# A change to a kernel

A Trainium2 kernel in Tile for eight cores. Each change is traced through the code before it is run; then its result is given, and at the end why.

## The inputs

From the reference program:

~~~python
kernel_name = 'mk_recurrent_d1_jaxref_r8_866521'
~~~

The reference program's inputs, by name, type and shape, before any split over the cores:

~~~text
L0_attn_x: bfloat16 [4, 1024, 128]
L0_attn_w_qkv: bfloat16 [384, 128]
L0_attn_b_qkv: bfloat16 [384]
L0_attn_w_lepe: bfloat16 [128, 1, 3]
L0_attn_b_lepe: bfloat16 [128]
L0_ffn_g_shared: bfloat16 [128]
L0_ffn_W1_s: bfloat16 [2, 128, 512]
L0_ffn_b1_s: bfloat16 [2, 512]
L0_ffn_W2_s: bfloat16 [2, 512, 128]
L0_ffn_b2_s: bfloat16 [2, 128]
L0_ffn_g_routed: bfloat16 [128]
L0_ffn_W1_r: bfloat16 [8, 128, 512]
L0_ffn_b1_r: bfloat16 [8, 512]
L0_ffn_W2_r: bfloat16 [8, 512, 128]
L0_ffn_b2_r: bfloat16 [8, 128]
L0_ffn_centroids: bfloat16 [128, 8]
~~~

## The kernel

This version passes the check below.

~~~python
import numpy as np
import ml_dtypes
from contextlib import ExitStack
from concourse import bass, mybir
AF = mybir.ActivationFunctionType
ALU = mybir.AluOpType
AX = mybir.AxisListType
F32 = mybir.dt.float32
BF16 = mybir.dt.bfloat16
I32 = mybir.dt.int32
C = 128
NK = 8
NQ = 4
NH = 16
NG = 4
NR = 8
CAP = 64
SHIFT = 75.0
CAP_MAX = CAP + 0.5
RS_MAX = 2.5e30
AVW = 5
def input_shard_spec():
    return {"L0_attn_x": (("core_a", "core_b"), None, None)}
def _tables():
    n = np.arange(1024, dtype=np.float32)[:, None]
    div = np.exp(np.arange(0, 8, 2, dtype=np.float32) * (-np.log(10000.0) / 8)).astype(np.float32)
    ang = (n * div).astype(np.float32)
    sin, cos = np.sin(ang), np.cos(ang)
    cs = np.repeat(cos, 2, axis=1)
    sn = np.repeat(sin, 2, axis=1)
    sn[:, 0::2] *= -1.0
    tok = np.arange(128)[:, None] * 4 + np.arange(4)[None, :]
    out = np.zeros((2, 128, 194), np.float32)
    ind = np.zeros((2, 3, 512), ml_dtypes.bfloat16)
    for h in range(2):
        order = np.concatenate([tok + 512 * h, tok + 512 * (1 - h)], axis=1)
        kc, ks = cs[order], sn[order]
        out[h, :, 0:64] = kc.reshape(128, 64)
        out[h, :, 64:128] = ks.reshape(128, 64)
        sc = np.float32(1.0 / np.sqrt(8.0))
        out[h, :, 128:160] = (kc[:, :4] * sc).reshape(128, 32)
        out[h, :, 160:192] = (ks[:, :4] * sc).reshape(128, 32)
        out[h, :, 192] = float(h == 1)
        out[h, :, 193] = float(h == 0)
        own = (tok + 512 * h).T.reshape(512)
        ind[h, 0] = own != 0
        ind[h, 1] = own != 1023
        ind[h, 2] = 1.0
    con = np.concatenate([np.eye(128), np.triu(np.ones((128, 128)), 1), np.tile(np.arange(1, CAP + 1), (128, 1))], axis=1)
    return out, ind, con.astype(ml_dtypes.bfloat16)
def kernel(tc, ins, outs):
    nc = tc.nc
    x = ins["L0_attn_x"]
    out = outs[0]
    tab_np, ind_np, con_np = _tables()
    tab_d = nc.inline_tensor(tab_np, name="rope_tab")
    ind_d = nc.inline_tensor(ind_np, name="lepe_ind")
    con_d = nc.inline_tensor(con_np, name="const_tab")
    def after(a, b):
        tc.add_manual_dep(a.ins, b.ins.name, mybir.DependencyInfo(mybir.DependencyClass.NoSync, mybir.DependencyReason.DATA), reason="order")
    def order(*insts):
        for a, b in zip(insts[1:], insts):
            after(a, b)
    pid = nc.sync.partition_id()
    half = pid % 2
    oth = 1 - half
    es = ExitStack()
    with es:
        P = es.enter_context(tc.sbuf_pool(name="const", bufs=1))
        W2 = es.enter_context(tc.sbuf_pool(name="work", bufs=2))
        PP = es.enter_context(tc.sbuf_pool(name="pp", bufs=6))
        PS = es.enter_context(tc.psum_pool(name="ps", bufs=3))
        PA = es.enter_context(tc.psum_pool(name="pa", bufs=1))
        def sbank(shape, dt, name):
            return PS.tile(shape, dt, name=name, tag="s")
        def abank(shape, dt, name):
            return PA.tile(shape, dt, name=name, tag="a")
        def mbank(shape, dt, name):
            return PA.tile(shape, dt, name=name, tag="m")
        x_sb = P.tile([128, NK, C], BF16, name="x_sb")
        xf = x[0, :, :]
        nc.sync.dma_start(out=x_sb[:, 0:4, :], in_=xf[bass.ds(half * 512, 512), :].rearrange("(p t) c -> p t c", t=4))
        nc.sync.dma_start(out=x_sb[:, 4:8, :], in_=xf[bass.ds(oth * 512, 512), :].rearrange("(p t) c -> p t c", t=4))
        con = P.tile([128, 256 + CAP], BF16, name="con")
        nc.scalar.dma_start(out=con[:], in_=con_d[:, :])
        ident, tri, iota = con[:, 0:128], con[:, 128:256], con[:, 256:256 + CAP]
        wq_sb = P.tile([128, 3, C], BF16, name="wq_sb")
        nc.scalar.dma_start(out=wq_sb[:], in_=ins["L0_attn_w_qkv"][:, :].rearrange("(s p) c -> p s c", p=128))
        brow = P.tile([128, 256], BF16, name="brow")
        nc.vector.memset(brow[:], 0.0)
        nc.scalar.dma_start(out=brow[0:1, :], in_=ins["L0_attn_b_qkv"][0:256].unsqueeze(0))
        cent = P.tile([128, 8], BF16, name="cent")
        nc.scalar.dma_start(out=cent[:], in_=ins["L0_ffn_centroids"][:, :])
        vrow = P.tile([42, C], BF16, name="vrow")
        nc.scalar.dma_start(out=vrow[0:8, :], in_=ins["L0_ffn_b1_s"][:, :].rearrange("e (k h) -> (e k) h", h=128))
        nc.scalar.dma_start(out=vrow[40:41, :], in_=ins["L0_ffn_g_shared"][:].unsqueeze(0))
        nc.sync.dma_start(out=vrow[41:42, :], in_=ins["L0_ffn_g_routed"][:].unsqueeze(0))
        nc.sync.dma_start(out=vrow[8:40, :], in_=ins["L0_ffn_b1_r"][:, :].rearrange("e (k h) -> (e k) h", h=128))
        w1 = P.tile([128, 10, 512], BF16, name="w1")
        w2 = P.tile([128, 10, 4, C], BF16, name="w2")
        nc.sync.dma_start(out=w1[:, 0:2, :], in_=ins["L0_ffn_W1_s"][:, :, :].rearrange("e c h -> c e h"))
        tab = P.tile([128, 194], F32, name="tab")
        nc.sync.dma_start(out=tab[:], in_=tab_d[bass.ds(half, 1), :, :].rearrange("o p f -> (o p) f"))
        nc.sync.dma_start(out=w1[:, 2:6, :], in_=ins["L0_ffn_W1_r"][0:4, :, :].rearrange("e c h -> c e h"))
        nc.sync.dma_start(out=w1[:, 6:10, :], in_=ins["L0_ffn_W1_r"][4:8, :, :].rearrange("e c h -> c e h"))
        lrow = P.tile([128, 5], BF16, name="lrow")
        nc.sync.dma_start(out=lrow[:, 0:3], in_=ins["L0_attn_w_lepe"][:, 0, :])
        nc.sync.dma_start(out=lrow[:, 3:4], in_=ins["L0_attn_b_lepe"][:].unsqueeze(1))
        nc.sync.dma_start(out=lrow[:, 4:5], in_=ins["L0_attn_b_qkv"][256:384].unsqueeze(1))
        nc.sync.dma_start(out=w2[:, 0:2, :, :], in_=ins["L0_ffn_W2_s"][:, :, :].rearrange("e (k h) c -> h e k c", h=128))
        nc.sync.dma_start(out=w2[:, 2:10, :, :], in_=ins["L0_ffn_W2_r"][:, :, :].rearrange("e (k h) c -> h e k c", h=128))
        b2 = P.tile([128, C], BF16, name="b2")
        nc.gpsimd.memset(b2[:], 0.0)
        nc.sync.dma_start(out=b2[0:8, :], in_=ins["L0_ffn_b2_r"][:, :])
        nc.sync.dma_start(out=b2[8:10, :], in_=ins["L0_ffn_b2_s"][:, :])
        indt = P.tile([128, 512], BF16, name="indt")
        nc.gpsimd.memset(indt[:], 0.0)
        nc.sync.dma_start(out=indt[0:3, :], in_=ind_d[bass.ds(half, 1), :, :].rearrange("o p f -> (o p) f"))
        nc.scalar.preload_act_table_set("natural_log_exp_and_others")
        ones0 = P.tile([128, 128], BF16, name="ones0")
        nc.vector.memset(ones0[:], 0.0)
        nc.vector.memset(ones0[0:1, :], 1.0)
        ones = P.tile([128, 128], BF16, name="ones")
        nc.vector.memset(ones[:], 1.0)
        kaug = [P.tile([128, NK, 4, 32], BF16, name=f"kaug{g}") for g in range(NG)]
        qaug = [P.tile([128, NQ, 4, 32], BF16, name=f"qaug{g}") for g in range(NG)]
        kT = [P.tile([128, NK, C], BF16, name=f"kT{g}") for g in range(NG)]
        qT = [P.tile([128, 4, 512], BF16, name=f"qT{g}") for g in range(NG)]
        sel = P.tile([128, NQ, NR, 128], BF16, name="sel")
        vaug = P.tile([128, NK, NH + AVW - 1, 9], BF16, name="vaug")
        gate = P.tile([128, NQ, 16], BF16, name="gate")
        gT = P.tile([128, NQ, C], BF16, name="gT")
        def zero(eng, ap):
            eng.memset(ap.bitcast(F32), 0.0)
        zero(nc.vector, sel[:].rearrange("p t e s -> p (t e s)"))
        zero(nc.vector, qT[0][:].rearrange("p h q -> p (h q)"))
        for g in range(NG):
            nc.gpsimd.memset(qaug[g][:, :, :, 24:32], 0.0)
            nc.gpsimd.memset(kaug[g][:, :, :, 24:32], 1.0)
        nc.gpsimd.memset(gate[:], 1.0)
        nc.gpsimd.memset(vaug[:, :, 0:NH, 8:9], 1.0)
        nc.gpsimd.memset(vaug[:, :, NH:, :], 0.0)
        nc.gpsimd.memset(gT[:], 0.0)
        xT_ps = abank([128, NQ, C], BF16, "xT_ps")
        for t in range(NQ):
            nc.tensor.transpose(xT_ps[:, t, :], x_sb[:, t, :], ident)
        xT = P.tile([128, NQ, C], BF16, name="xT")
        nc.scalar.copy(xT[:], xT_ps[:])
        wt_ps = mbank([128, 3, C], BF16, "wt_ps")
        for s in range(3):
            nc.tensor.transpose(wt_ps[:, s, :], wq_sb[:, s, :], ident)
        wT = P.tile([128, 384], BF16, name="wT")
        nc.scalar.copy(wT[:], wt_ps[:].rearrange("p s c -> p (s c)"))
        k_ps = sbank([128, NK, C], F32, "k_ps")
        q_ps = sbank([128, NQ, C], F32, "q_ps")
        for b in range(2):
            nc.tensor.matmul(k_ps[:, 4 * b:4 * b + 4, :], lhsT=ones0[:], rhs=brow[:, 128:256].unsqueeze(1).to_broadcast([128, 4, 128]), start=True, stop=False, skip_group_check=True)
        nc.tensor.matmul(q_ps[:], lhsT=ones0[:], rhs=brow[:, 0:128].unsqueeze(1).to_broadcast([128, 4, 128]), start=True, stop=False, skip_group_check=True)
        eps2 = float(np.finfo(np.float32).eps)
        st = P.tile([128, NK, 6], F32, name="st")
        sa = P.tile([128, 12], F32, name="sa")
        sd = P.tile([128, NK], F32, name="sd")
        sv = P.tile([128, NK], F32, name="sv")
        lnv = P.tile([128, 12], F32, name="lnv")
        r = P.tile([128, 12], F32, name="r")
        nb = P.tile([128, 12], F32, name="nb")
        xn = P.tile([128, NK, C], BF16, name="xn")
        xr = P.tile([128, NQ, C], BF16, name="xr")
        xnT = P.tile([128, NK, C], BF16, name="xnT")
        xrS = P.tile([128, NQ, C], BF16, name="xrS")
        for t in range(NK):
            nc.vector.bn_stats(out=st[:, t, :], in_=x_sb[:, t, :])
        nc.vector.tensor_tensor(out=sd[:], in0=st[:, :, 1], in1=st[:, :, 4], op=ALU.subtract)
        nc.vector.tensor_tensor(out=sv[:], in0=st[:, :, 2], in1=st[:, :, 5], op=ALU.add)
        nc.vector.scalar_tensor_tensor(out=sd[:], in0=sd[:], scalar=32.0, in1=sd[:], op0=ALU.mult, op1=ALU.mult)
        nc.vector.tensor_tensor(out=sa[:, 0:8], in0=st[:, :, 1], in1=st[:, :, 4], op=ALU.add)
        nc.vector.tensor_tensor(out=sv[:], in0=sd[:], in1=sv[:], op=ALU.add)
        nc.vector.tensor_scalar(out=lnv[:, 0:8], in0=sv[:], scalar1=1.0 / 128, scalar2=1e-5, op0=ALU.mult, op1=ALU.add)
        nc.vector.tensor_scalar(out=lnv[:, 8:12], in0=sv[:, 0:4], scalar1=(1.0 + eps2) / 128, scalar2=1e-5 * eps2, op0=ALU.mult, op1=ALU.add)
        nc.vector.tensor_copy(sa[:, 8:12], sa[:, 0:4])
        nc.scalar.activation(lnv[:], lnv[:], AF.Ln)
        nc.scalar.activation(r[:], lnv[:], AF.Exp, scale=-0.5)
        nb_i = nc.vector.scalar_tensor_tensor(out=nb[:], in0=sa[:], scalar=-0.5, in1=r[:], op0=ALU.mult, op1=ALU.mult)
        for t in range(NK):
            if t < 5:
                xn_i = nc.vector.tensor_scalar(out=xn[:, t, :], in0=x_sb[:, t, :], scalar1=r[:, t:t + 1], scalar2=nb[:, t:t + 1], op0=ALU.mult, op1=ALU.add)
            else:
                nc.scalar.activation(xn[:, t, :], x_sb[:, t, :], AF.Identity, bias=nb[:, t:t + 1], scale=r[:, t:t + 1])
        for t in range(NQ):
            xr_last = nc.gpsimd.tensor_scalar(out=xr[:, t, :], in0=x_sb[:, t, :], scalar1=r[:, 8 + t:9 + t], scalar2=nb[:, 8 + t:9 + t], op0=ALU.mult, op1=ALU.add)
        xt_ps = sbank([128, 2, NK, C], BF16, "xt_ps")
        for t in range(NK):
            nc.tensor.transpose(xt_ps[:, t // 4, t % 4, :], xn[:, t, :], ident)
        xnT_i = nc.vector.tensor_copy(xnT[:, 0:4, :], xt_ps[:, 0, 0:4, :])
        xnT_a = nc.scalar.copy(xnT[:, 4:8, :], xt_ps[:, 1, 0:4, :])
        k_mm = []
        for t in range(4):
            nc.tensor.matmul(q_ps[:, t, :], lhsT=xnT[:, t, :], rhs=wT[:, 0:128], start=False, stop=True, skip_group_check=True)
        for t in range(NK):
            k_mm.append(nc.tensor.matmul(k_ps[:, t, :], lhsT=xnT[:, t, :], rhs=wT[:, 128:256], start=False, stop=True, skip_group_check=True))
        phk = P.tile([128, NK, NH, 8], F32, name="phk")
        phq = P.tile([128, NQ, NH, 8], F32, name="phq")
        ek = P.tile([128, NK, C], F32, name="ek")
        eq = P.tile([128, NQ, C], F32, name="eq")
        exps = []
        exps.append(nc.scalar.activation(eq[:], q_ps[:], AF.Exp))
        exps.append(nc.scalar.activation(ek[:], k_ps[:], AF.Exp))
        vt_ps = mbank([128, 42], BF16, "vt_ps")
        nc.tensor.transpose(vt_ps[:], vrow[:], ident[0:42, 0:42])
        fcols = P.tile([128, 42], F32, name="fcols")
        fc_i = nc.vector.tensor_copy(fcols[:], vt_ps[:])
        lg = mbank([128, 5, 8], F32, "lg")
        for t in range(NQ):
            nc.tensor.matmul(lg[:, t, :], lhsT=xT[:, t, :], rhs=cent[:], start=True, stop=True)
        nc.tensor.matmul(lg[:, 4, :], lhsT=ones[:], rhs=cent[:], start=True, stop=True)
        lcs = P.tile([128, 8], F32, name="lcs")
        sg = P.tile([128, NQ, 8], F32, name="sg")
        m8 = P.tile([128, NQ, 8], F32, name="m8")
        ss = P.tile([128, NQ], F32, name="ss")
        lt = P.tile([128, NQ, 8], F32, name="lt")
        mask = P.tile([128, NQ, 8], BF16, name="mask")
        posm = P.tile([128, NQ, 8], BF16, name="posm")
        d = [nb_i, fc_i, xn_i]
        d.append(nc.vector.tensor_copy(lcs[:], lg[:, 4, :]))
        d.append(nc.vector.tensor_tensor(out=lt[:], in0=lcs[:].unsqueeze(1).to_broadcast([128, NQ, 8]), in1=nb[:, 0:4].unsqueeze(2).to_broadcast([128, NQ, 8]), op=ALU.mult))
        d.append(nc.vector.tensor_tensor(out=sg[:], in0=lg[:, 0:4, :], in1=r[:, 0:4].unsqueeze(2).to_broadcast([128, NQ, 8]), op=ALU.mult))
        d.append(nc.vector.tensor_tensor(out=sg[:], in0=sg[:], in1=lt[:], op=ALU.add))
        d.append(xnT_i)
        sg_i = nc.scalar.activation(sg[:], sg[:], AF.Exp, scale=-1.0)
        order(sg_i, xnT_a, *exps)
        d.append(nc.vector.tensor_scalar_add(sg[:], sg[:], 1.0))
        d.append(nc.vector.reciprocal(sg[:], sg[:]))
        for t in range(NQ):
            d.append(nc.vector.max(out=m8[:, t, :], in_=sg[:, t, :]))
        d.append(nc.vector.tensor_tensor(out=mask[:], in0=sg[:], in1=m8[:, :, 1:2].to_broadcast([128, NQ, 8]), op=ALU.is_ge))
        pos_ps = mbank([128, NQ, 8], F32, "pos_ps")
        pos_i = nc.tensor.matmul(pos_ps[:], lhsT=tri, rhs=mask[:], start=True, stop=True)
        after(k_mm[4], pos_i)
        d.append(nc.vector.tensor_reduce(out=ss[:], in_=sg[:], axis=AX.X, op=ALU.add))
        d.append(nc.vector.reciprocal(ss[:], ss[:]))
        d.append(nc.vector.scalar_tensor_tensor(out=posm[:], in0=pos_ps[:], scalar=1.0, in1=mask[:], op0=ALU.add, op1=ALU.mult))
        d.append(nc.vector.tensor_scalar_min(eq[:], eq[:], 1.0))
        d.append(nc.vector.scalar_tensor_tensor(out=phq[:].rearrange("p t h d -> p t (h d)"), in0=q_ps[:], scalar=1.0, in1=eq[:], op0=ALU.add, op1=ALU.max))
        def build_sel(o):
            return nc.vector.tensor_tensor(out=sel[:, o::2, :, CAP * o:CAP * o + CAP], in0=iota.unsqueeze(1).unsqueeze(1).to_broadcast([128, 2, NR, CAP]), in1=posm[:, o::2, :].unsqueeze(3).to_broadcast([128, 2, NR, CAP]), op=ALU.is_equal)
        d.append(build_sel(0))
        xr_ps = abank([128, NQ, C], BF16, "xr_ps")
        for t in range(NQ):
            nc.tensor.transpose(xr_ps[:, t, :], xr[:, t, :], ident)
        d.append(nc.vector.tensor_scalar(out=xrS[:], in0=xr_ps[:], scalar1=fcols[:, 40:41], scalar2=None, op0=ALU.mult))
        d.append(build_sel(1))
        hts = [P.tile([128, 4, 512], BF16, name=f"ht{e}") for e in range(2)]
        htr = [P.tile([128, 4, 4 * CAP], BF16, name=f"htr{e}") for e in range(NR)]
        gelus = []
        def up_shared(e, cp):
            hp = sbank([128, 2, 512], F32, "hp")
            for j in range(2):
                c = 2 * cp + j
                nc.tensor.matmul(hp[:, j, :], lhsT=w1[:, e, 128 * c:128 * c + 128], rhs=xrS[:].rearrange("p t c -> p (t c)"), start=True, stop=True)
            for j in range(2):
                c = 2 * cp + j
                i = nc.scalar.activation(hts[e][:, c, :], hp[:, j, :], AF.Gelu, bias=fcols[:, 4 * e + c:4 * e + c + 1])
                if not gelus:
                    for x_ in exps:
                        after(i, x_)
                gelus.append(i)
        for g in range(1, NG):
            zero(nc.gpsimd, qT[g][:].rearrange("p h q -> p (h q)"))
        es.enter_context(tc.manual_schedule(engines={mybir.EngineType.PE, mybir.EngineType.Activation}))
        d.append(nc.vector.tensor_tensor(out=sg[:], in0=sg[:], in1=mask[:], op=ALU.mult))
        d.append(nc.vector.tensor_tensor(out=gate[:, :, 0:8], in0=sg[:], in1=ss[:].unsqueeze(2).to_broadcast([128, NQ, 8]), op=ALU.mult))
        xg = P.tile([128, NQ, NR, CAP], BF16, name="xg")
        def gather(t):
            o = CAP * (t % 2)
            xg_ps = (abank if t >= 2 else mbank)([128, NR, CAP], F32, "xg_ps")
            nc.tensor.matmul(xg_ps[:], lhsT=xr[:, t, :], rhs=sel[:, t, :, o:o + CAP], start=True, stop=True)
            d.append(nc.vector.tensor_scalar(out=xg[:, t, :, :], in0=xg_ps[:], scalar1=fcols[:, 41:42], scalar2=None, op0=ALU.mult))
        up_shared(0, 0)
        up_shared(0, 1)
        gather(0)
        gather(2)
        up_shared(1, 0)
        gather(1)
        gather(3)
        up_shared(1, 1)
        d.append(nc.vector.tensor_scalar_min(ek[:], ek[:], 1.0))
        d.append(nc.vector.scalar_tensor_tensor(out=phk[:].rearrange("p t h d -> p t (h d)"), in0=k_ps[:], scalar=1.0, in1=ek[:], op0=ALU.add, op1=ALU.max))
        order(*d)
        for o in range(2):
            part = sel[:, o::2, :, CAP * o:CAP * o + CAP]
            nc.gpsimd.tensor_tensor(out=part, in0=part, in1=gate[:, o::2, 0:8].unsqueeze(3).to_broadcast([128, 2, NR, CAP]), op=ALU.mult)
        def up_routed(e):
            hp = sbank([128, 4, 4 * CAP], F32, "hr")
            for c in range(4):
                nc.tensor.matmul(hp[:, c, :], lhsT=w1[:, 2 + e, 128 * c:128 * c + 128], rhs=xg[:, :, e, :], start=True, stop=True)
            for c in range(4):
                j = 8 + 4 * e + c
                gelus.append(nc.scalar.activation(htr[e][:, c, :], hp[:, c, :], AF.Gelu, bias=fcols[:, j:j + 1]))
        def norms(ph, nt):
            sq = P.tile([128, nt, NH, 8], F32, name=f"sq{nt}")
            n2 = P.tile([128, nt, NH], F32, name=f"n2_{nt}")
            nc.gpsimd.tensor_tensor(out=sq[:], in0=ph[:], in1=ph[:], op=ALU.mult)
            nc.vector.tensor_reduce(out=n2[:], in_=sq[:], axis=AX.X, op=ALU.add)
            return n2
        nk = norms(phk, NK)
        nq = norms(phq, NQ)
        mkb = P.tile([128, NH], BF16, name="mkb")
        nc.vector.tensor_reduce(out=mkb[:], in_=nk[:].rearrange("p t h -> p h t"), axis=AX.X, op=ALU.max)
        def norm_a():
            mk_ps = mbank([16, 128], BF16, "mk_ps")
            nc.tensor.transpose(mk_ps[:], mkb[:], ident)
            mkx = P.tile([16, 1], F32, name="mkx")
            nc.vector.tensor_reduce(out=mkx[:], in_=mk_ps[:], axis=AX.X, op=ALU.max)
            nc.vector.tensor_scalar(out=mkd[:], in0=ident[0:16, 0:16], scalar1=mkx[:], scalar2=1.01 / 8, op0=ALU.mult, op1=ALU.mult)
        mkd = P.tile([16, 16], BF16, name="mkd")
        z = P.tile([128, NQ, NH], F32, name="z")
        y0 = P.tile([128, NQ, NH], F32, name="y0")
        yi = P.tile([128, NQ, NH], F32, name="yi")
        def norm_b():
            mb_ps = mbank([128, NH], F32, "mb_ps")
            nc.tensor.matmul(mb_ps[:], lhsT=ones[0:16, :], rhs=mkd[:], start=True, stop=True)
            nc.vector.tensor_tensor(out=z[:], in0=nq[:], in1=mb_ps[:].unsqueeze(1).to_broadcast([128, NQ, NH]), op=ALU.mult)
            nc.vector.tensor_scalar(out=y0[:].bitcast(I32), in0=z[:].bitcast(I32), scalar1=0.5, scalar2=float(0x1FBD1DF5), op0=ALU.mult, op1=ALU.add)
            nc.vector.reciprocal(yi[:], y0[:])
            nc.vector.tensor_tensor(out=yi[:], in0=yi[:], in1=z[:], op=ALU.mult)
            nc.vector.tensor_tensor(out=y0[:], in0=y0[:], in1=yi[:], op=ALU.add)
        def rope(ph, nt, tco, aug, is_q, g):
            src = ph[:, :, 4 * g:4 * g + 4, :]
            t1 = W2.tile([128, nt, 4, 8], F32, name=f"t1_{nt}")
            t2 = W2.tile([128, nt, 4, 8], F32, name=f"t2_{nt}")
            ct = tab[:, tco:tco + nt * 8].rearrange("p (t d) -> p t d", d=8).unsqueeze(2).to_broadcast([128, nt, 4, 8])
            so = tco + nt * 8
            stt = tab[:, so:so + nt * 8].rearrange("p (t d) -> p t d", d=8).unsqueeze(2).to_broadcast([128, nt, 4, 8])
            for par in range(2):
                i = nc.gpsimd.tensor_tensor(out=t2[:, :, :, par::2], in0=src[:, :, :, 1 - par::2], in1=stt[:, :, :, par::2], op=ALU.mult)
            nc.vector.tensor_tensor(out=t1[:], in0=src, in1=ct, op=ALU.mult)
            nc.vector.tensor_tensor(out=t1[:], in0=t1[:], in1=t2[:], op=ALU.add)
            ho = (0, 8) if is_q else (0, 16)
            lo = 16 if is_q else 8
            nc.vector.tensor_copy(aug[:, :, :, ho[0]:ho[0] + 8], t1[:])
            nc.vector.tensor_tensor(out=aug[:, :, :, lo:lo + 8], in0=t1[:], in1=aug[:, :, :, 0:8], op=ALU.subtract)
            return nc.gpsimd.tensor_copy(aug[:, :, :, ho[1]:ho[1] + 8], aug[:, :, :, 0:8])
        def dve_k(g):
            return rope(phk, NK, 0, kaug[g], False, g)
        def dve_q(g):
            return rope(phq, NQ, 128, qaug[g], True, g)
        def dve_m(g):
            nc.vector.tensor_scalar(out=qaug[g][:, :, :, 24], in0=y0[:, :, 4 * g:4 * g + 4], scalar1=-0.5, scalar2=SHIFT, op0=ALU.mult, op1=ALU.add)
        held = {}
        def bank_of(name, shape, dt, bank=mbank):
            if name not in held:
                held[name] = bank(shape, dt, name)
            return held[name]
        def pe_k(g, part, bank=mbank):
            ktp = bank_of(f"ktp{g}", [128, NK, C], BF16, bank)
            for t in range(4 * part, 4 * part + 4):
                nc.tensor.transpose(ktp[:, t, :], kaug[g][:, t, :, :].rearrange("p h d -> p (h d)"), ident)
            if part == 1:
                nc.vector.tensor_copy(kT[g][:], ktp[:])
        def pe_q(g, bank=mbank):
            qtp = bank_of(f"qtp{g}", [128, NQ, C], BF16, bank)
            for t in range(NQ):
                nc.tensor.transpose(qtp[:, t, :], qaug[g][:, t, :, :].rearrange("p h d -> p (h d)"), ident)
            for h in range(4):
                hs = slice(32 * h, 32 * h + 32)
                j = nc.vector.tensor_copy(qT[g][hs, h, :], qtp[hs, :, :].rearrange("p t c -> p (t c)"))
            return j
        selT = P.tile([128, NQ, NR, 128], BF16, name="selT")
        def sel_trans(t, b):
            stp = bank_of(f"stp{t}", [128, NR, 128], BF16)
            for e in range(4 * b, 4 * b + 4):
                nc.tensor.transpose(stp[:, e, :], sel[:, t, e, :], ident)
            if b == 1:
                nc.vector.tensor_copy(selT[:, t, :, :], stp[:])
        up_routed(0)
        up_routed(1)
        v_ps = sbank([128, NK, C], F32, "v_ps")
        for t in range(NK):
            nc.tensor.matmul(v_ps[:, t, :], lhsT=xnT[:, t, :], rhs=wT[:, 256:384], start=True, stop=True)
        dve_q(0)
        dve_k(0)
        up_routed(2)
        up_routed(3)
        norm_a()
        up_routed(4)
        pe_k(0, 0, abank)
        pe_k(0, 1, abank)
        norm_b()
        for g in range(NG):
            dve_m(g)
        for b in range(2):
            nc.vector.tensor_copy(vaug[:, 4 * b:4 * b + 4, 0:NH, 0:8], v_ps[:, 4 * b:4 * b + 4, :].rearrange("p t (h d) -> p t h d", d=8))
        up_routed(5)
        up_routed(6)
        dve_mark = pe_q(0)
        up_routed(7)
        dve_k(1)
        pool_mark = dve_q(1)
        for g in (2, 3):
            dve_k(g)
            dve_q(g)
        xh = P.tile([128, NQ, C], F32, name="xh")
        wl = P.tile([128, 3, C], BF16, name="wl")
        vecT = P.tile([128, C], BF16, name="vecT")
        lep = P.tile([128, NQ, C], F32, name="lep")
        facc = P.tile([128, NQ, C], F32, name="facc")
        sh3 = P.tile([128, 2, C], BF16, name="sh3")
        yg = P.tile([128, NR, 2, C], BF16, name="yg")
        def gates():
            gp = mbank([16, NQ, C], BF16, "gp")
            for t in range(NQ):
                nc.tensor.transpose(gp[:, t, :], gate[:, t, :], ident)
            nc.vector.tensor_copy(gT[0:16, :, :], gp[:])
            for t in range(NQ):
                i = nc.gpsimd.tensor_scalar(out=xh[:, t, :], in0=x_sb[:, t, :], scalar1=r[:, t:t + 1], scalar2=nb[:, t:t + 1], op0=ALU.mult, op1=ALU.add)
                after(i, pool_mark)
        def down(e, tp):
            y = bank_of(f"y{e // 2}", [128, 2, 2, C], F32)
            for c in range(4):
                nc.tensor.matmul(y[:, e % 2, tp, :], lhsT=htr[e][:, c, 128 * tp:128 * tp + 128], rhs=w2[:, 2 + e, c, :], start=(c == 0), stop=(c == 3))
            if e % 2 == 1 and tp == 1:
                nc.vector.tensor_copy(yg[:, e - 1:e + 1, :, :], y[:])
        def ffn_sum(t, part):
            fp = bank_of("fps", [128, NQ, C], F32)
            if part == 0:
                nc.tensor.matmul(fp[:, t, :], lhsT=gT[:, t, :], rhs=b2[:], start=True, stop=False)
            if part < 2:
                for c in range(4):
                    nc.tensor.matmul(fp[:, t, :], lhsT=hts[part][:, c, 128 * t:128 * t + 128], rhs=w2[:, part, c, :], start=False, stop=False)
            else:
                for e in range(4 * part - 8, 4 * part - 4):
                    nc.tensor.matmul(fp[:, t, :], lhsT=selT[:, t, e, :], rhs=yg[:, e, t // 2, :], start=False, stop=(e == NR - 1))
        def silu_a():
            nc.vector.tensor_tensor(out=facc[:], in0=held["fps"][:], in1=xh[:], op=ALU.add)
        def silu_b():
            sl = P.tile([128, NQ, C], F32, name="sl")
            nc.scalar.activation(sl[:], facc[:], AF.Tanh, scale=0.5)
            nc.vector.scalar_tensor_tensor(out=facc[:], in0=sl[:], scalar=1.0, in1=facc[:], op0=ALU.add, op1=ALU.mult)
            nc.vector.scalar_tensor_tensor(out=lep[:], in0=lep[:], scalar=0.5, in1=facc[:], op0=ALU.mult, op1=ALU.mult)
            nc.vector.tensor_tensor(out=lep[:], in0=lep[:], in1=x_sb[:, 0:4, :], op=ALU.add)
        wlf = P.tile([128, 5], F32, name="wlf")
        wv = P.tile([128, 3, C], BF16, name="wv")
        vec = P.tile([128, C], BF16, name="vec")
        def lepe_w():
            i = nc.vector.tensor_copy(wlf[:], lrow[:])
            after(i, dve_mark)
            bl, bv = wlf[:, 3:4], wlf[:, 4:5]
            for d in range(3):
                nc.vector.tensor_scalar(out=wv[:, d, :], in0=wq_sb[:, 2, :], scalar1=wlf[:, d:d + 1], scalar2=None, op0=ALU.mult)
            after(nc.gpsimd.memset(vec[:], 0.0), pool_mark)
            nc.vector.tensor_tensor(out=vec[:, 0:1], in0=bv, in1=wlf[:, 0:1], op=ALU.mult)
            nc.vector.tensor_tensor(out=vec[:, 1:2], in0=bv, in1=wlf[:, 2:3], op=ALU.mult)
            tmp = P.tile([128, 1], F32, name="ltmp")
            nc.vector.scalar_tensor_tensor(out=tmp[:], in0=wlf[:, 1:2], scalar=1.0, in1=bv, op0=ALU.add, op1=ALU.mult)
            nc.vector.tensor_tensor(out=vec[:, 2:3], in0=tmp[:], in1=bl, op=ALU.add)
            for i in (nc.gpsimd.tensor_copy(sh3[:, 0, 1:128], xnT[:, 3, 0:127]),
                      nc.gpsimd.tensor_copy(sh3[:, 1, 0:127], xnT[:, 0, 1:128]),
                      nc.gpsimd.tensor_tensor(out=sh3[:, 0, 0:1], in0=xnT[:, 7, 127:128], in1=tab[:, 192:193], op=ALU.mult),
                      nc.gpsimd.tensor_tensor(out=sh3[:, 1, 127:128], in0=xnT[:, 4, 0:1], in1=tab[:, 193:194], op=ALU.mult)):
                after(i, pool_mark)
        def lepe_t():
            lp = mbank([128, 4, C], BF16, "lp")
            for d in range(3):
                nc.tensor.transpose(lp[:, d, :], wv[:, d, :], ident)
            nc.tensor.transpose(lp[:, 3, :], vec[:], ident)
            nc.vector.tensor_copy(wl[:], lp[:, 0:3, :])
            nc.vector.tensor_copy(vecT[:], lp[:, 3, :])
        def lepe(t):
            lps = bank_of("lps", [128, NQ, C], F32)
            left = sh3[:, 0, :] if t == 0 else xnT[:, t - 1, :]
            right = sh3[:, 1, :] if t == 3 else xnT[:, t + 1, :]
            nc.tensor.matmul(lps[:, t, :], lhsT=left, rhs=wl[:, 0, :], start=True, stop=False)
            nc.tensor.matmul(lps[:, t, :], lhsT=xnT[:, t, :], rhs=wl[:, 1, :], start=False, stop=False)
            nc.tensor.matmul(lps[:, t, :], lhsT=right, rhs=wl[:, 2, :], start=False, stop=False)
            nc.tensor.matmul(lps[:, t, :], lhsT=indt[:, 128 * t:128 * t + 128], rhs=vecT[:], start=False, stop=True)
            if t == 3:
                nc.vector.tensor_copy(lep[:], lps[:])
        def part(f, *a):
            return lambda: f(*a)
        chunks = [part(pe_k, 1, 0), part(pe_k, 1, 1), None, part(pe_q, 1), None]
        chunks += [part(sel_trans, t, b) for t in range(2) for b in range(2)]
        chunks += [part(pe_k, 2, 0), part(pe_k, 2, 1), part(pe_q, 2)]
        chunks += [part(sel_trans, t, b) for t in range(2, 4) for b in range(2)]
        chunks += [part(pe_k, 3, 0), part(pe_k, 3, 1), part(pe_q, 3), gates]
        chunks += [part(down, e, tp) for e in range(NR) for tp in range(2)]
        chunks += [lepe_w, lepe_t] + [part(lepe, t) for t in range(NQ)]
        chunks += [part(ffn_sum, t, q) for t in range(NQ) for q in range(4)]
        chunks += [silu_a, None, silu_b]
        ov = out[:, :, :].rearrange("b s c -> (b s) c").rearrange("(r p t) c -> p r t c", r=8, t=4)
        unit = 0
        mines = [P.tile([128, 2 * C + 2], BF16, name=f"mine{ph}") for ph in range(2)]
        everys = [P.tile([128, 8, 2 * C + 2], BF16, name=f"every{ph}") for ph in range(2)]
        rss = P.tile([128, 2, NG, 2, 4], F32, name="rss")
        bad = P.tile([128, 4], F32, name="bad")
        atts = [P.tile([128, 2, NH, 8], F32, name=f"att{ph}") for ph in range(2)]
        def combine(ph, c0, c1):
            tl = slice(2 * ph, 2 * ph + 2)
            cs = slice(c0, c1)
            af = atts[ph][:].rearrange("p t h d -> p t (h d)")[:, :, cs]
            nc.vector.scalar_tensor_tensor(out=af, in0=af, scalar=0.5, in1=facc[:, tl, cs], op0=ALU.mult, op1=ALU.mult)
            nc.vector.tensor_tensor(out=mines[ph][:, 0:2 * C].rearrange("p (t c) -> p t c", c=C)[:, :, cs], in0=af, in1=lep[:, tl, cs], op=ALU.add)
        def send(ph):
            every = everys[ph]
            with tc.collective(replica_groups=[list(range(8))], shared_outs=[every[:]], sems=1) as cc:
                (recv,) = cc.sems
                cc.remote_dma_broadcast_einops(every[:], mines[ph][:], remote_sem=recv, repeat="R p f -> S p R f")
                cc.wait_inc(recv, 16, acquire=[every[:]])
            nc.sync.dma_start(out=ov[:, :, 2 * ph:2 * ph + 2, :], in_=every[:, :, 0:2 * C].rearrange("p r (t c) -> p r t c", c=C))
        def unsafe_sums(k):
            nc.vector.tensor_reduce(out=bad[:, k:k + 1], in_=rss[:].rearrange("p a g t h -> p (a g) (t h)")[:, 4 * k:4 * k + 4 , :], axis=AX.XY, op=ALU.max)
            nc.vector.tensor_scalar(out=bad[:, k:k + 1], in0=bad[:, k:k + 1], scalar1=RS_MAX, scalar2=None, op0=ALU.is_ge)
        ready = []
        units = [(ph, g, kc) for ph in range(2) for g in range(NG) for kc in range(NK)]
        sc, pr, avs = {}, {}, {}
        def qk(u):
            ph, g, kc = units[u]
            sc[u] = sbank([128, 4, 256], F32, "s")
            for h in (0, 2, 1, 3):
                hs = slice(64 * (h // 2), 64 * (h // 2) + 64)
                nc.tensor.matmul(sc[u][:, h, :], lhsT=kT[g][hs, kc, :], rhs=qT[g][hs, h, 256 * ph:256 * ph + 256], start=True, stop=True)
        def expo(u):
            pr[u] = PP.tile([128, 4, 256], BF16, name="p")
            i = nc.scalar.activation(pr[u][:], sc[u][:], AF.Exp)
            if u == 0 and not avs:
                for x_ in gelus:
                    after(i, x_)
        def rescale(u):
            ph, g, kc = units[u]
            av = avs[u // NK]
            rs = rss[:, ph, g, :, :]
            nc.vector.reciprocal(rs, av[:, :, :, 0, 8])
            nc.vector.tensor_tensor(out=atts[ph][:, :, 4 * g:4 * g + 4, :], in0=av[:, :, :, 0, 0:8], in1=rs.unsqueeze(3).to_broadcast([128, 2, 4, 8]), op=ALU.mult)
        def values(u, again=False):
            ph, g, kc = units[u]
            if kc == 0:
                avs[u // NK] = abank([128, 2, 4, AVW, 9], F32, "av")
            av = avs[u // NK]
            for h in range(4):
                for t in range(2):
                    nc.tensor.matmul(av[:, t, h, :, :], lhsT=pr[u][:, h, 128 * t:128 * t + 128], rhs=vaug[:, kc, 4 * g + h:4 * g + h + AVW, :], start=(kc == 0 and h == 0 and t == 0), stop=(kc == NK - 1), skip_group_check=True)
            if again:
                if kc == NK - 1:
                    rescale(u)
                return
            if u < len(chunks) and chunks[u]:
                chunks[u]()
            if u + 1 == len(chunks):
                combine(0, 0, C)
                nc.gpsimd.memset(mines[0][:, 2 * C:], 0.0)
                send(0)
                if ready:
                    combine(1, 0, 32 * len(ready))
            if kc == NK - 1:
                rescale(u)
                if ph == 1:
                    ready.append(g)
                    if u + 1 >= len(chunks):
                        combine(1, 32 * g, 32 * g + 32)
        qk(0)
        qk(1)
        for u in range(0, len(units), 2):
            expo(u)
            expo(u + 1)
            if u + 2 < len(units):
                qk(u + 2)
                qk(u + 3)
            values(u)
            values(u + 1)
            if u == 48:
                unsafe_sums(0)
                nc.vector.tensor_reduce(out=bad[:, 2:3], in_=posm[:].rearrange("p t e -> p (t e)"), axis=AX.X, op=ALU.max)
                nc.vector.tensor_scalar(out=bad[:, 2:3], in0=bad[:, 2:3], scalar1=CAP_MAX, scalar2=None, op0=ALU.is_gt)
                nc.vector.tensor_tensor(out=bad[:, 3:4], in0=bad[:, 0:1], in1=bad[:, 2:3], op=ALU.max)
        unsafe_sums(1)
        nc.vector.tensor_tensor(out=mines[1][:, 2 * C:], in0=bad[:, 1:2].to_broadcast([128, 2]), in1=bad[:, 3:4].to_broadcast([128, 2]), op=ALU.max)
        send(1)
        fl = P.tile([128, 1], BF16, name="fl")
        nc.vector.tensor_reduce(out=fl[:], in_=everys[1][:, :, 2 * C], axis=AX.X, op=ALU.max)
        fl_ps = mbank([1, 1], F32, "fl_ps")
        nc.tensor.matmul(fl_ps[:], lhsT=fl[:], rhs=ones[:, 0:1], start=True, stop=True)
        fli = P.tile([1, 1], I32, name="fli")
        nc.vector.tensor_copy(fli[:], fl_ps[:])
        redo = nc.values_load(fli[0:1, 0:1], min_val=0, max_val=128)
        with tc.If(redo > 0, preferred_fallthrough_block=False):
            held.clear()
            xrR = P.tile([128, NQ, C], BF16, name="xrR")
            xr2_ps = abank([128, NQ, C], BF16, "xr2_ps")
            for t in range(NQ):
                nc.tensor.transpose(xr2_ps[:, t, :], xr[:, t, :], ident)
            nc.vector.tensor_scalar(out=xrR[:], in0=xr2_ps[:], scalar1=fcols[:, 41:42], scalar2=None, op0=ALU.mult)
            f2 = mbank([128, NQ, C], F32, "fps2")
            for t in range(NQ):
                nc.tensor.matmul(f2[:, t, :], lhsT=gT[:, t, :], rhs=b2[:], start=True, stop=False)
                for e in range(2):
                    for c in range(4):
                        nc.tensor.matmul(f2[:, t, :], lhsT=hts[e][:, c, 128 * t:128 * t + 128], rhs=w2[:, e, c, :], start=False, stop=(e == 1 and c == 3))
            nc.vector.tensor_tensor(out=facc[:], in0=f2[:], in1=xh[:], op=ALU.add)
            for e in range(NR):
                hd = W2.tile([128, 4, 512], BF16, name="hd")
                for cp in range(2):
                    hp = sbank([128, 2, 512], F32, "hp")
                    for j in range(2):
                        c = 2 * cp + j
                        nc.tensor.matmul(hp[:, j, :], lhsT=w1[:, 2 + e, 128 * c:128 * c + 128], rhs=xrR[:].rearrange("p t c -> p (t c)"), start=True, stop=True)
                    for j in range(2):
                        c = 2 * cp + j
                        nc.scalar.activation(hd[:, c, :], hp[:, j, :], AF.Gelu, bias=fcols[:, 8 + 4 * e + c:9 + 4 * e + c])
                yd = mbank([128, NQ, C], F32, "yd")
                for t in range(NQ):
                    for c in range(4):
                        nc.tensor.matmul(yd[:, t, :], lhsT=hd[:, c, 128 * t:128 * t + 128], rhs=w2[:, 2 + e, c, :], start=(c == 0), stop=(c == 3))
                yw = W2.tile([128, NQ, C], F32, name="yw")
                nc.vector.tensor_tensor(out=yw[:], in0=yd[:], in1=gate[:, :, e:e + 1].to_broadcast([128, NQ, C]), op=ALU.mult)
                nc.vector.tensor_tensor(out=facc[:], in0=facc[:], in1=yw[:], op=ALU.add)
            for t in range(NQ):
                lepe(t)
            silu_b()
            mx = P.tile([128, NQ, NH], F32, name="mx")
            for g in range(NG):
                nc.vector.memset(qaug[g][:, :, :, 24:25], 0.0)
                pe_q(g)
                held.clear()
                for t in range(NQ):
                    for h in range(4):
                        hs = slice(64 * (h // 2), 64 * (h // 2) + 64)
                        sq_ps = sbank([128, 2, 512], F32, "sq_ps")
                        for b in range(2):
                            nc.tensor.matmul(sq_ps[:, b, :], lhsT=qT[g][hs, h, 128 * t:128 * t + 128], rhs=kT[g][hs, 4 * b:4 * b + 4, :], start=True, stop=True)
                        nc.vector.tensor_reduce(out=mx[:, t, 4 * g + h:4 * g + h + 1], in_=sq_ps[:], axis=AX.XY, op=ALU.max)
                nc.vector.tensor_scalar(out=qaug[g][:, :, :, 24], in0=mx[:, :, 4 * g:4 * g + 4], scalar1=-1.0, scalar2=None, op0=ALU.mult)
                pe_q(g)
                held.clear()
            for u in range(len(units)):
                qk(u)
                expo(u)
                values(u, True)
            for ph in range(2):
                combine(ph, 0, C)
            for ph in range(2):
                send(ph)
~~~

## The check

Each version is built for the chip and then run in the instruction-level simulator with its race detector on. The run must end, and the outputs must be finite and agree with the reference within bounds. A version can fail by a data race, a semaphore race, a deadlock, NaN or inf, wrong values, a read of memory that it has not written, or a refusal by the build. The simulator fills memory that was never written with NaN and refuses most reads of bytes that still belong to an earlier tile. Tile gives a tile its slot at its first write; tiles of one tag take their slots in the order in which the code first writes them, while other ready work may be reordered; a deadlock over slots is found when the kernel is built.

## Change 1, to the kernel above

~~~diff
--- before.py
+++ after.py
@@ -17,7 +17,7 @@
 CAP = 64
 SHIFT = 75.0
 CAP_MAX = CAP + 0.5
-RS_MAX = 2.5e30
+B_MAX = 72.0
 AVW = 5
 def input_shard_spec():
     return {"L0_attn_x": (("core_a", "core_b"), None, None)}
@@ -324,6 +324,12 @@
             nc.vector.reciprocal(yi[:], y0[:])
             nc.vector.tensor_tensor(out=yi[:], in0=yi[:], in1=z[:], op=ALU.mult)
             nc.vector.tensor_tensor(out=y0[:], in0=y0[:], in1=yi[:], op=ALU.add)
+        bad = P.tile([128, 2], F32, name="bad")
+        def checks():
+            nc.vector.tensor_reduce(out=bad[:, 0:1], in_=z[:].rearrange("p t h -> p (t h)"), axis=AX.X, op=ALU.max)
+            nc.vector.tensor_reduce(out=bad[:, 1:2], in_=posm[:].rearrange("p t e -> p (t e)"), axis=AX.X, op=ALU.max)
+            nc.vector.tensor_scalar(out=bad[:, 0:1], in0=bad[:, 0:1], scalar1=B_MAX * B_MAX, scalar2=None, op0=ALU.is_gt)
+            nc.vector.tensor_scalar(out=bad[:, 1:2], in0=bad[:, 1:2], scalar1=CAP_MAX, scalar2=bad[:, 0:1], op0=ALU.is_gt, op1=ALU.max)
         def rope(ph, nt, tco, aug, is_q, g):
             src = ph[:, :, 4 * g:4 * g + 4, :]
             t1 = W2.tile([128, nt, 4, 8], F32, name=f"t1_{nt}")
@@ -490,8 +496,6 @@
         unit = 0
         mines = [P.tile([128, 2 * C + 2], BF16, name=f"mine{ph}") for ph in range(2)]
         everys = [P.tile([128, 8, 2 * C + 2], BF16, name=f"every{ph}") for ph in range(2)]
-        rss = P.tile([128, 2, NG, 2, 4], F32, name="rss")
-        bad = P.tile([128, 4], F32, name="bad")
         atts = [P.tile([128, 2, NH, 8], F32, name=f"att{ph}") for ph in range(2)]
         def combine(ph, c0, c1):
             tl = slice(2 * ph, 2 * ph + 2)
@@ -506,9 +510,6 @@
                 cc.remote_dma_broadcast_einops(every[:], mines[ph][:], remote_sem=recv, repeat="R p f -> S p R f")
                 cc.wait_inc(recv, 16, acquire=[every[:]])
             nc.sync.dma_start(out=ov[:, :, 2 * ph:2 * ph + 2, :], in_=every[:, :, 0:2 * C].rearrange("p r (t c) -> p r t c", c=C))
-        def unsafe_sums(k):
-            nc.vector.tensor_reduce(out=bad[:, k:k + 1], in_=rss[:].rearrange("p a g t h -> p (a g) (t h)")[:, 4 * k:4 * k + 4 , :], axis=AX.XY, op=ALU.max)
-            nc.vector.tensor_scalar(out=bad[:, k:k + 1], in0=bad[:, k:k + 1], scalar1=RS_MAX, scalar2=None, op0=ALU.is_ge)
         ready = []
         units = [(ph, g, kc) for ph in range(2) for g in range(NG) for kc in range(NK)]
         sc, pr, avs = {}, {}, {}
@@ -527,9 +528,9 @@
         def rescale(u):
             ph, g, kc = units[u]
             av = avs[u // NK]
-            rs = rss[:, ph, g, :, :]
-            nc.vector.reciprocal(rs, av[:, :, :, 0, 8])
-            nc.vector.tensor_tensor(out=atts[ph][:, :, 4 * g:4 * g + 4, :], in0=av[:, :, :, 0, 0:8], in1=rs.unsqueeze(3).to_broadcast([128, 2, 4, 8]), op=ALU.mult)
+            rs = W2.tile([128, 2, 4], F32, name="rs")
+            nc.vector.reciprocal(rs[:], av[:, :, :, 0, 8])
+            nc.vector.tensor_tensor(out=atts[ph][:, :, 4 * g:4 * g + 4, :], in0=av[:, :, :, 0, 0:8], in1=rs[:].unsqueeze(3).to_broadcast([128, 2, 4, 8]), op=ALU.mult)
         def values(u, again=False):
             ph, g, kc = units[u]
             if kc == 0:
@@ -546,7 +547,8 @@
                 chunks[u]()
             if u + 1 == len(chunks):
                 combine(0, 0, C)
-                nc.gpsimd.memset(mines[0][:, 2 * C:], 0.0)
+                checks()
+                nc.vector.tensor_copy(mines[0][:, 2 * C:], bad[:, 1:2].to_broadcast([128, 2]))
                 send(0)
                 if ready:
                     combine(1, 0, 32 * len(ready))
@@ -566,21 +568,14 @@
                 qk(u + 3)
             values(u)
             values(u + 1)
-            if u == 48:
-                unsafe_sums(0)
-                nc.vector.tensor_reduce(out=bad[:, 2:3], in_=posm[:].rearrange("p t e -> p (t e)"), axis=AX.X, op=ALU.max)
-                nc.vector.tensor_scalar(out=bad[:, 2:3], in0=bad[:, 2:3], scalar1=CAP_MAX, scalar2=None, op0=ALU.is_gt)
-                nc.vector.tensor_tensor(out=bad[:, 3:4], in0=bad[:, 0:1], in1=bad[:, 2:3], op=ALU.max)
-        unsafe_sums(1)
-        nc.vector.tensor_tensor(out=mines[1][:, 2 * C:], in0=bad[:, 1:2].to_broadcast([128, 2]), in1=bad[:, 3:4].to_broadcast([128, 2]), op=ALU.max)
-        send(1)
         fl = P.tile([128, 1], BF16, name="fl")
-        nc.vector.tensor_reduce(out=fl[:], in_=everys[1][:, :, 2 * C], axis=AX.X, op=ALU.max)
+        nc.vector.tensor_reduce(out=fl[:], in_=everys[0][:, :, 2 * C], axis=AX.X, op=ALU.max)
         fl_ps = mbank([1, 1], F32, "fl_ps")
         nc.tensor.matmul(fl_ps[:], lhsT=fl[:], rhs=ones[:, 0:1], start=True, stop=True)
         fli = P.tile([1, 1], I32, name="fli")
         nc.vector.tensor_copy(fli[:], fl_ps[:])
         redo = nc.values_load(fli[0:1, 0:1], min_val=0, max_val=128)
+        send(1)
         with tc.If(redo > 0, preferred_fallthrough_block=False):
             held.clear()
             xrR = P.tile([128, NQ, C], BF16, name="xrR")
~~~

### Trace

**Step 1. The diff, hunk by hunk.**
- Constants: `RS_MAX` goes, `B_MAX = 72.0` comes.
- After `norm_b`: `bad` becomes a [128, 2] F32 tile in pool `P`. A new `checks()` has four VectorE instructions on `z`, `posm` and `bad`.
- Before `atts`: `rss` and the old [128, 4] `bad` are removed.
- After `send`: `unsafe_sums` is removed.
- `rescale`: `rs` becomes a `W2` tile [128, 2, 4] F32, two slots under its own tag, in place of a slice of `rss`.
- `values`, at `u + 1 == len(chunks)`: the GpSimd memset of `mines[0][:, 2 * C:]` becomes `checks()` and a VectorE copy of `bad[:, 1:2]` into those two columns.
- Main loop and tail: the `u == 48` block, `unsafe_sums(1)` and the `tensor_tensor` into `mines[1][:, 2 * C:]` go. `fl` now reads `everys[0]`, and `send(1)` moves below `values_load`.

**Step 2. Are removed names still used?** `RS_MAX` was used only in `unsafe_sums`. `rss` was used in `unsafe_sums`, which is removed, and in `rescale`, which is rewritten. `bad` with columns 2 and 3 appeared only in the removed block and, for column 3, in the removed `tensor_tensor` into `mines[1][:, 2 * C:]`. No dangling name remains in the printed code.

**Step 3. When does `checks()` run?** The chunk list counts 5, then 4 (9), 3 (12), 4 (16), 4 with `gates` (20), 16 for `down` (36), 2 plus 4 for lepe (42), 16 for `ffn_sum` (58), and 3 (61). So `u + 1 == len(chunks)` holds at u = 60, of 64 units. `z` is written in `norm_b()`, called before the units begin, and nothing later overwrites it: the following lines write `y0` and `yi`. `posm` is written by the `scalar_tensor_tensor` in the router section and is only read afterwards. Both inputs exist under those names.

**Step 4. Are the four instructions legal?** The first reduce takes [128, 64] F32 to [128, 1], and the second [128, 32] BF16 to [128, 1] F32, both by max along the free axis. The third is a compare with immediate 5184.0. The fourth has an immediate `CAP_MAX` and a pointer scalar `bad[:, 0:1]`, then max. A [P, 1] pointer operand is what the Trainium skill's page on VectorE allows. All operands are SBUF and start at partition 0, so no quadrant rule is touched. Column 0 is written by instruction three before instruction four reads it; this is a same-engine read after write, and Tile places the waits for it.

**Step 5. Does `rs` hold up in two slots?** `rescale` runs at u = 7, 15, …, 63, eight times. Each `rs` is written by the reciprocal and read by the next `tensor_tensor`, and nothing reads it later. The third use takes the slot of the first, whose reader is an earlier VectorE instruction. No cycle forms. Space falls: `rss` was 256 bytes per partition, `rs` is twice 32 before padding.

**Step 6. Is the flag in `mines[0]` complete before `send(0)`?** `combine(0, 0, C)` writes columns 0 to 255 of `mines[0]`, for t in 0..1 and 128 channels each. The copy writes columns 256 and 257 from `bad[:, 1:2].to_broadcast([128, 2])`. The tile is [128, 258], so all of it is written before the broadcast reads `mines[0][:]`. Then `fl` reads `everys[0][:, :, 2 * C]`, which `cc.wait_inc(recv, 16, acquire=[every[:]])` acquires. The value is 0 or 1, finite. The output DMA also only reads `everys[0]`, so there is no conflict.

**Step 7. Does moving `send(1)` after `values_load` create a cycle?** The flag depends on `everys[0]` alone, received from the collective opened at u = 60. Every core sends that without needing anything from `send(1)`. All eight cores then reach `send(1)` before `tc.If`, in the same order. In `fl`'s chain the `m` bank was last held by `fps`, which `silu_a` has read. No wait closes on itself.

**Step 8. What writes `mines[1]` now?** At u = 60 `ready` is [0, 1, 2], from u = 39, 47 and 55. So `combine(1, 0, 96)` writes channels 0 to 95 of both t. At u = 63, `ready.append(3)` and `u + 1 >= len(chunks)` give `combine(1, 96, 128)`. Through `mines[ph][:, 0:2 * C]` these cover columns 0 to 255 exactly.

Columns 256 and 257 remain. Their only writer before the change was `nc.vector.tensor_tensor(out=mines[1][:, 2 * C:], ...)`, which is deleted. The new `tensor_copy` names `mines[0]` alone. No memset covers `mines[1]`.

**Step 9. Does anything read those two columns?** `send(1)` executes `cc.remote_dma_broadcast_einops(every[:], mines[ph][:], ...)` with ph = 1. The source is the whole [128, 258] tile, two BF16 per partition of it unwritten: 4 bytes on each of 128 partitions, on every core, on every schedule. `mines[1]` is a `P` tile under its own name with one slot, so no earlier generation of it filled the bytes. They hold the NaN fill, or an earlier occupant's data if the place was used before.

**Step 10. Could the garbage be harmless?** Downstream, the output DMA takes `every[:, :, 0:2 * C]`, and `fl` now reads `everys[0]`. So the two columns of `everys[1]` reach no output and no branch, and output values would stay right. However, the check counts the read of unwritten memory itself as a failure, and the DMA source does contain it. Only a simulator that lets a DMA carry the fill through unexamined would miss it.

**Step 11. Could the redo condition change the values?** `z` is the squared score bound, compared with 72². Below it the shifted exponent stays above about 75 − 144 = −69, which is finite in F32 and BF16. Above it the redo branch recomputes everything. Neither direction gives a wrong value on the printed lines, though the branch would again send `mines[1]` with its tail unwritten.

**Step 12. Weighing.** The new checks, the rotated `rs`, and the flag through `everys[0]` all hold. The certain fault is the broadcast of `mines[1][:]` in `send(1)`, whose last two columns lost their only writer. The forecast is a read of never-written memory. The remaining doubt is whether the simulator objects to a copy whose bytes nobody consumes.

Verdict before the run: it reads memory that it has not written, or goes out of bounds (chance of passing: 17 in 100).

### Result

The version read memory that it had not written, or went out of bounds.

~~~text
concourse.bass_interp.WorkerFailure: Worker process crashed during simulation: 3 (exit code 1)
Worker 3 raised RuntimeError: Attempt to read data for sbuf tensor mine1_592 (id: 115) accessed memory that's partially uninitialized
~~~

## Trying a fix

Steps 8 and 9 found this fault: `mine1_592` is `mines[1]`, and "partially uninitialized" fits columns 256 and 257, whose writer the change deleted. Worker 3 reports the read. A repair can write both before `send(1)`; one memset also serves the redo branch's second send.

~~~diff
--- before.py
+++ after.py
@@ -550,4 +550,5 @@
                 checks()
                 nc.vector.tensor_copy(mines[0][:, 2 * C:], bad[:, 1:2].to_broadcast([128, 2]))
+                nc.gpsimd.memset(mines[1][:, 2 * C:], 0.0)
                 send(0)
                 if ready:
~~~

The two `combine` calls cover columns 0 to 255 of `mines[1]` and the memset covers 256 and 257, so the broadcast source is fully written. The memset adds no tile and overlaps neither `combine`. The flag still comes only from `everys[0]`. What remains is a second fault that the stop hid: the moved `send(1)` or the redo branch's repeated sends may show a race. That risk is modest beside the reported fault. Chance of passing: 83 in 100.

The patched version passed the check.

The run confirms that columns 256 and 257 of `mines[1]` were the missing bytes; the patched version was not run on a chip. The patch cures the fault by giving both a value before `send(1)`, and gives up no part of the change. It still sends two columns that nothing reads: narrowing `mines[1]` and `everys[1]` to 2 * C columns would drop them.

## Why change 1 failed

The rule comes from the stated check: a version can fail by a read of memory never written, whether or not anything uses the bytes later. A transfer reads its whole source, and `send` passes all of `mines[ph][:]`.

In the passing kernel `nc.vector.tensor_tensor(out=mines[1][:, 2 * C:], ...)` stood before `send(1)` and filled what `combine` leaves.

By the code only the checker objects: on a chip (not run) stray bits would land in columns of `everys[1]` that nothing reads.

The trace in hindsight. The forecast was right. Step 8 decided it, and step 9 tied the columns to the whole-tile broadcast.

Step 5 is false in "eight times": `values(u, True)` in the redo arm calls `rescale` too, so the program holds sixteen calls. The slot argument still holds, each `rs` being read at once.

Step 11 is false in "the redo branch recomputes everything": it reuses `kT`, `vaug`, `hts`, `gT` and `gate`.

The failing run settles the doubt of steps 10 and 12: the simulator does object to unwritten bytes that nobody consumes. The patched version passed with `send(1)` still below `values_load`, so the check found no fault in the order that step 7 examined. The runs shown do not tell whether the arm was taken or gives right values.

To carry over. When a change moves a flag from one buffer to another, check that the old buffer's flag columns keep a writer wherever a transfer still reads the whole tile, even if no one uses those columns at the far end.
